# A change to a kernel

A Trainium2 kernel in Tile for eight cores. Each change is traced through the code before it is run; then its result is given, and at the end why.

## The inputs

From the reference program:

~~~python
kernel_name = 'mk_seq_postln_d1_jaxref_r4_5ff5ba'
~~~

The reference program's inputs, by name, type and shape, before any split over the cores:

~~~text
L0_attn_x: bfloat16 [4, 1024, 512]
L0_attn_wq: bfloat16 [512, 512]
L0_attn_bq: bfloat16 [512]
L0_attn_wk: bfloat16 [512, 512]
L0_attn_bk: bfloat16 [512]
L0_attn_wv: bfloat16 [512, 512]
L0_attn_bv: bfloat16 [512]
L0_attn_wo: bfloat16 [512, 512]
L0_attn_bo: bfloat16 [512]
L0_ffn_gate_w: bfloat16 [8, 512]
L0_ffn_w_gate: bfloat16 [8, 256, 512]
L0_ffn_w_up: bfloat16 [8, 256, 512]
L0_ffn_w_down: bfloat16 [8, 512, 256]
L0_ffn_sh_gate: bfloat16 [512, 512]
L0_ffn_sh_up: bfloat16 [512, 512]
L0_ffn_sh_down: bfloat16 [512, 512]
L0_ffn_se_gate_w: bfloat16 [1, 512]
~~~

## The kernel

This version passes the check below.

~~~python
import struct
import concourse.bass as bass
import concourse.tile as tile
from concourse import mybir
from concourse.kernels.custom_comms.mesh import tile_mesh_allgather_device
BF = mybir.dt.bfloat16
F32 = mybir.dt.float32
ACT = mybir.ActivationFunctionType
OP = mybir.AluOpType
AX = mybir.AxisListType
S_C = 3.2
SHIFT0 = 10.0
SAFE_LO, SAFE_HI = 1e-30, 1e30
MINUS1X2 = struct.unpack("<f", b"\x80\xbf\x80\xbf")[0]
def input_shard_spec():
    return {"L0_attn_x": (("core_a", "core_b"), None, None)}
def kernel(tc, ins, outs):
    nc = tc.nc
    out = outs[0]
    x = ins["L0_attn_x"][0]
    pid = nc.partition_id()
    half = pid % 2
    with (
        tc.sbuf_pool(name="w", bufs=1) as wp,
        tc.sbuf_pool(name="a", bufs=1) as ap_,
        tc.sbuf_pool(name="wk", bufs=2) as wk,
        tc.psum_pool(name="ps", bufs=2) as psS,
        tc.psum_pool(name="pm", bufs=2) as psM,
        tc.psum_pool(name="pv", bufs=1) as psV,
    ):
        with tc.block(name="main", schedule_with_timeline_sim=True):
            def mm():
                return psM.tile([128, 512], F32, name="mm", tag="mm")
            def loadT(name, src2d, k, rows):
                t = wp.tile([128, k, rows], BF, name=name)
                nc.sync.dma_start_transpose(out=t[:], in_=src2d)
                return t
            xT = ap_.tile([128, 4, 1024], BF, name="xT")
            x_own = x[bass.ds(half * 512, 512), :]
            x_oth = x[bass.ds((1 - half) * 512, 512), :]
            wqT = loadT("wqT", ins["L0_attn_wq"][:, :], 4, 512)
            nc.sync.dma_start_transpose(out=xT[:, :, 0:512], in_=x_own)
            wkT = loadT("wkT", ins["L0_attn_wk"][:, :], 4, 512)
            nc.sync.dma_start_transpose(out=xT[:, :, 512:1024], in_=x_oth)
            wvT = loadT("wvT", ins["L0_attn_wv"][:, :], 4, 512)
            woT = loadT("woT", ins["L0_attn_wo"][:, :], 4, 512)
            shgT = loadT("shgT", ins["L0_ffn_sh_gate"][:, :], 4, 512)
            shuT = loadT("shuT", ins["L0_ffn_sh_up"][:, :], 4, 512)
            shdT = loadT("shdT", ins["L0_ffn_sh_down"][:, :], 4, 512)
            wgT = loadT("wgT", ins["L0_ffn_w_gate"][:, :, :].flatten_outer_dims(), 4, 2048)
            wuT = loadT("wuT", ins["L0_ffn_w_up"][:, :, :].flatten_outer_dims(), 4, 2048)
            wdT = loadT("wdT", ins["L0_ffn_w_down"][:, :, :].flatten_outer_dims(), 2, 4096)
            bqT = wp.tile([128, 4], BF, name="bqT")
            bvT = wp.tile([128, 4], BF, name="bvT")
            with nc.allow_non_contiguous_dma(reason="512-element bias vectors"):
                nc.gpsimd.dma_start(out=bqT[:], in_=ins["L0_attn_bq"][:].rearrange("(j p) -> p j", p=128))
                nc.gpsimd.dma_start(out=bvT[:], in_=ins["L0_attn_bv"][:].rearrange("(j p) -> p j", p=128))
            bo = wp.tile([1, 512], BF, name="bo")
            nc.gpsimd.dma_start(out=bo[:], in_=ins["L0_attn_bo"][:].rearrange("(o c) -> o c", o=1))
            g9 = wp.tile([9, 512], BF, name="g9")
            nc.gpsimd.dma_start(out=g9[0:8, :], in_=ins["L0_ffn_gate_w"][:, :])
            nc.gpsimd.dma_start(out=g9[8:9, :], in_=ins["L0_ffn_se_gate_w"][:, :])
            xres = ap_.tile([128, 4, 512], BF, name="xres")
            nc.sync.dma_start(out=xres[:], in_=x_own.rearrange("(j p) c -> p j c", p=128))
            wz = wp.tile([128, 512], BF, name="wz")
            nc.vector.memset(wz[:], 0.0)
            pw = mm()
            for _ in range(16):
                nc.tensor.matmul(pw[:], lhsT=wz[:, 0:128], rhs=wz[:], start=True, stop=True)
            QA = ap_.tile([128, 4, 512], BF, name="QA")
            QB = ap_.tile([128, 4, 512], BF, name="QB")
            KA = ap_.tile([128, 4, 1024], BF, name="KA")
            KB = ap_.tile([128, 4, 1024], BF, name="KB")
            V = ap_.tile([128, 8, 16, 33], BF, name="V")
            warm = wp.tile([128, 1], F32, name="warm")
            nc.vector.memset(warm[:], 0.0)
            nc.scalar.activation(out=warm[:], in_=warm[:], func=ACT.Exp)
            mhalf = wp.tile([128, 1], F32, name="mhalf")
            nc.vector.memset(mhalf[:], -0.5)
            E = wp.tile([128, 128], BF, name="E")
            nc.vector.memset(E[:], 0.0)
            for src, dst in ((0, 32), (64, 96), (32, 0), (96, 64)):
                nc.vector.memset(E[src:src + 32, dst:dst + 1], S_C * S_C / 256.0)
            nc.vector.memset(V[:, :, :, 32:33], 1.0)
            for j0, j1 in ((0, 1), (1, 4)):
                for t, eng in ((KA, nc.vector), (KB, nc.gpsimd)):
                    for r in (32, 96):
                        eng.memset(t[r:r + 1, j0:j1, :].bitcast(F32), MINUS1X2)
            onesq = wp.tile([128, 128], BF, name="onesq")
            nc.vector.memset(onesq[:], 1.0)
            ones1 = wp.tile([1, 128], BF, name="ones1")
            nc.vector.memset(ones1[:], 1.0)
            identf = wp.tile([128, 128], F32, name="identf")
            ident = wp.tile([128, 128], BF, name="ident")
            nc.gpsimd.memset(identf[:], 0.0)
            nc.gpsimd.affine_select(out=identf[:], in_=identf[:], compare_op=OP.not_equal,
                                    fill=1.0, base=0, pattern=[[-1, 128]], channel_multiplier=1)
            nc.vector.tensor_copy(ident[:], identf[:])
            RS = 1.0 / 32.0 ** 0.5
            bqs = wp.tile([128, 4], F32, name="bqs")
            nc.vector.tensor_scalar(out=bqs[:], in0=bqT[:], scalar1=RS, scalar2=None, op0=OP.mult)
            ksum = ap_.tile([128, 4, 2], F32, name="ksum")
            kneg = ap_.tile([128, 4], F32, name="kneg")
            kss = ap_.tile([128, 4], F32, name="kss")
            Ejs, qsqs = {}, {}
            def k_proj(j):
                kr = wk.tile([128, 1024], BF, name="kraw")
                for hh in range(2):
                    p = mm()
                    for c in range(4):
                        nc.tensor.matmul(p[:], lhsT=wkT[:, c, j * 128:(j + 1) * 128],
                                         rhs=xT[:, c, hh * 512:(hh + 1) * 512],
                                         start=(c == 0), stop=(c == 3))
                    nc.scalar.activation(out=kr[:, hh * 512:(hh + 1) * 512], in_=p[:], func=ACT.Identity,
                                         accum_out=ksum[:, j, hh:hh + 1])
                nc.vector.tensor_scalar(out=kneg[:, j:j + 1], in0=ksum[:, j, 0:1], scalar1=ksum[:, j, 1:2],
                                        scalar2=-1.0 / 1024, op0=OP.add, op1=OP.mult)
                sqj = wk.tile([128, 256], BF, name="sqj")
                nc.scalar.activation(out=sqj[:], in_=kr[:, 0:256], func=ACT.Square,
                                     bias=kneg[:, j:j + 1], accum_out=kss[:, j:j + 1])
                Ej = wk.tile([128, 128], BF, name="Ej")
                nc.vector.tensor_scalar(out=Ej[:], in0=E[:], scalar1=kss[:, j:j + 1], scalar2=None, op0=OP.mult)
                for eng, dst, do, so in ((nc.vector, KA, 0, 0), (nc.vector, KA, 64, 64),
                                         (nc.vector, KB, 0, 32), (nc.vector, KB, 64, 96)):
                    eng.tensor_scalar(out=dst[do:do + 32, j, :], in0=kr[so:so + 32, :],
                                      scalar1=kneg[so:so + 32, j:j + 1], scalar2=None, op0=OP.add)
                Ejs[j] = Ej
            def k_shift(j):
                p2 = mm()
                nc.tensor.matmul(p2[:], lhsT=Ejs.pop(j)[:], rhs=qsqs.pop(j)[:], start=True, stop=True)
                sh = wk.tile([128, 512], F32, name="sh")
                nc.vector.tensor_scalar(out=sh[:].bitcast(mybir.dt.int32), in0=p2[:].bitcast(mybir.dt.int32),
                                        scalar1=0.5, scalar2=float(0x1FBD1DF5), op0=OP.mult, op1=OP.add)
                for dst, do, so in ((QA, 32, 32), (QA, 96, 96), (QB, 32, 0), (QB, 96, 64)):
                    nc.vector.tensor_scalar(out=dst[do:do + 1, j, :], in0=sh[so:so + 1, :], scalar1=SHIFT0,
                                            scalar2=None, op0=OP.add)
            def q_proj(j):
                p = mm()
                for c in range(4):
                    nc.tensor.matmul(p[:], lhsT=wqT[:, c, j * 128:(j + 1) * 128], rhs=xT[:, c, 0:512],
                                     start=(c == 0), stop=(c == 3))
                qr = wk.tile([128, 512], BF, name="qraw", bufs=4)
                nc.scalar.activation(out=qr[:], in_=p[:], func=ACT.Identity, bias=bqs[:, j:j + 1], scale=RS)
                qsq = wk.tile([128, 512], BF, name="qsq", bufs=4)
                nc.vector.tensor_tensor(out=qsq[:], in0=qr[:], in1=qr[:], op=OP.mult)
                qsqs[j] = qsq
                for dst, do, so in ((QA, 0, 0), (QA, 64, 64), (QB, 0, 32), (QB, 64, 96)):
                    nc.gpsimd.tensor_copy(dst[do:do + 32, j, :], qr[so:so + 32, :])
            def v_proj(kt, eng):
                p = mm()
                for c in range(4):
                    nc.tensor.matmul(p[:], lhsT=xT[:, c, kt * 128:(kt + 1) * 128], rhs=wvT[:, c, :],
                                     start=(c == 0), stop=(c == 3))
                src_ = p[:].rearrange("p (h d) -> p h d", d=32)
                if eng == "act":
                    nc.scalar.copy(V[:, kt, :, 0:32], src_)
                else:
                    nc.vector.tensor_copy(V[:, kt, :, 0:32], src_)
            xresb = xres
            gT = wp.tile([128, 4, 9], BF, name="gT")
            def late_setup():
                p = mm()
                for c in range(4):
                    nc.tensor.matmul(p[:], lhsT=bvT[:, c:c + 1].to_broadcast([128, 128]), rhs=woT[:, c, :],
                                     start=(c == 0), stop=False)
                nc.tensor.matmul(p[:], lhsT=ones1[:], rhs=bo[:], start=False, stop=True)
                bob = ap_.tile([128, 512], F32, name="bob")
                nc.vector.tensor_copy(bob[:], p[:])
                for j in range(4):
                    nc.gpsimd.tensor_tensor(out=xresb[:, j, :], in0=xres[:, j, :], in1=bob[:], op=OP.add)
                pg = psM.tile([128, 4, 16], BF, name="pg", tag="mm")
                for c in range(4):
                    nc.tensor.transpose(pg[:, c, 0:9], g9[:, c * 128:(c + 1) * 128], ident[0:9, 0:9])
                nc.vector.tensor_copy(gT[:], pg[:, :, 0:9])
            of = out[:, :, :].flatten_outer_dims().rearrange("(r q p) c -> p q r c", q=4, p=128)
            ctxs = {}
            pending = []
            pvs = {}
            rcs = ap_.tile([128, 4, 16], F32, name="rcs")
            def a_qk(q, j, ab):
                QX, KX = ((QA, KA), (QB, KB))[ab]
                Ps = []
                for kh in range(2):
                    s = psS.tile([128, 2, 4, 128], F32, name="s", tag="s")
                    for k4 in range(4):
                        kt = kh * 4 + k4
                        for hd in range(2):
                            nc.tensor.matmul(
                                s[:, hd, k4, :],
                                lhsT=KX[64 * hd:64 * hd + 33, j, kt * 128:(kt + 1) * 128],
                                rhs=QX[64 * hd:64 * hd + 33, j, q * 128:(q + 1) * 128],
                                start=True, stop=True)
                    P = wk.tile([128, 2, 4, 128], BF, name="P", bufs=6)
                    nc.scalar.activation(out=P[:], in_=s[:], func=ACT.Exp)
                    Ps.append(P)
                pending.append((q, j, ab, Ps))
            def a_pv():
                q, j, ab, Ps = pending.pop(0)
                pair = j // 2
                if j % 2 == 0 and ab == 0:
                    pvs[0] = psV.tile([128, 8, 33], F32, name="pvacc", tag="pvacc")
                pv = pvs[0]
                for kh in range(2):
                    for hd in range(2):
                        head = 4 * j + ab + 2 * hd
                        for k4 in range(4):
                            kt = kh * 4 + k4
                            nc.tensor.matmul(pv[:, head - 8 * pair, :], lhsT=Ps[kh][:, hd, k4, :],
                                             rhs=V[:, kt, head, :],
                                             start=(j % 2 == 0 and ab == 0 and kh == 0 and hd == 0 and k4 == 0),
                                             stop=(kt == 7), skip_group_check=True)
                if j % 2 == 1 and ab == 1:
                    if pair == 0:
                        ctxs[q] = wk.tile([128, 16, 32], BF, name="ctx", bufs=3)
                    rc = rcs[:, q, 8 * pair:8 * pair + 8]
                    nc.vector.reciprocal(rc, pv[:, :, 32])
                    nc.vector.tensor_tensor(
                        out=ctxs[q][:, 8 * pair:8 * pair + 8, :], in0=pv[:, :, 0:32],
                        in1=rc.unsqueeze(2).to_broadcast([128, 8, 32]), op=OP.mult)
            def layernorm(dst, src, parts=1):
                st = wk.tile([128, nc.vector.BN_STATS_DIM], F32, name="st")
                nc.vector.bn_stats(out=st[:], in_=src)
                mv = wk.tile([128, nc.vector.BN_AGGR_DIM], F32, name="mv")
                nc.vector.bn_aggr(out=mv[:], in_=st[:])
                rs = wk.tile([128, 1], F32, name="rs")
                nc.vector.tensor_scalar(out=rs[:], in0=mv[:, 1:2], scalar1=1e-5, scalar2=None, op0=OP.add)
                nc.gpsimd.tensor_tensor(out=rs[:], in0=rs[:], in1=mhalf[:], op=OP.pow)
                w = 512 // parts
                for i in range(parts):
                    nc.vector.tensor_scalar(out=dst[:, i * w:(i + 1) * w], in0=src[:, i * w:(i + 1) * w],
                                            scalar1=mv[:, 0:1], scalar2=rs[:],
                                            op0=OP.subtract, op1=OP.mult)
            def transpose4(src):
                pt = psM.tile([128, 4, 128], BF, name="pt", tag="mm")
                for c in range(4):
                    nc.tensor.transpose(pt[:, c, :], src[:, c * 128:(c + 1) * 128], ident[:])
                t = wk.tile([128, 4, 128], BF, name="tT", bufs=4)
                nc.vector.tensor_copy(t[:], pt[:])
                return t
            def ffn_head(q, st):
                cT = transpose4(ctxs.pop(q)[:].rearrange("p h d -> p (h d)"))
                yield
                po = mm()
                for c in range(4):
                    nc.tensor.matmul(po[:], lhsT=cT[:, c, :], rhs=woT[:, c, :], start=(c == 0), stop=(c == 3))
                x1 = wk.tile([128, 512], F32, name="x1")
                nc.vector.tensor_tensor(out=x1[:], in0=po[:], in1=xresb[:, q, :], op=OP.add)
                x2 = wk.tile([128, 512], BF, name="x2")
                layernorm(x2[:], x1[:])
                yield
                x2T = transpose4(x2[:])
                yield
                pr = mm()
                for c in range(4):
                    nc.tensor.matmul(pr[:, 0:9], lhsT=x2T[:, c, :], rhs=gT[:, c, :], start=(c == 0), stop=(c == 3))
                sc = wk.tile([128, 9], F32, name="sc")
                nc.vector.tensor_copy(sc[:], pr[:, 0:9])
                top = wk.tile([128, 8], F32, name="top")
                nc.vector.max(top[:], sc[:, 0:8])
                nm = wk.tile([128, 1], F32, name="nm")
                nc.vector.tensor_scalar(out=nm[:], in0=top[:, 0:1], scalar1=-1.0, scalar2=None, op0=OP.mult)
                ex = wk.tile([128, 8], F32, name="ex")
                nc.scalar.activation(out=ex[:], in_=sc[:, 0:8], func=ACT.Exp, bias=nm[:])
                sg = wk.tile([128, 1], F32, name="sg")
                nc.scalar.activation(out=sg[:], in_=sc[:, 8:9], func=ACT.Tanh, scale=0.5)
                exm = wk.tile([128, 8], F32, name="exm")
                ssum = wk.tile([128, 1], F32, name="ssum")
                nc.vector.scalar_tensor_tensor(out=exm[:], in0=sc[:, 0:8], scalar=top[:, 1:2], in1=ex[:],
                                               op0=OP.is_ge, op1=OP.mult, accum_out=ssum[:])
                nc.vector.reciprocal(ssum[:], ssum[:])
                comb = wk.tile([128, 9], BF, name="comb")
                nc.vector.tensor_scalar(out=comb[:, 0:8], in0=exm[:], scalar1=ssum[:], scalar2=0.5,
                                        op0=OP.mult, op1=OP.mult)
                nc.vector.tensor_scalar(out=comb[:, 8:9], in0=sg[:], scalar1=0.25, scalar2=0.25,
                                        op0=OP.mult, op1=OP.add)
                st["x2"], st["x2T"], st["comb"] = x2, x2T, comb
                yield
                combB = wk.tile([128, 9, 128], BF, name="combB")
                for g0, n in ((5, 4), (1, 4), (0, 1)):
                    pb = mm()
                    for e in range(n):
                        nc.tensor.matmul(pb[:, e * 128:(e + 1) * 128],
                                         lhsT=comb[:, g0 + e:g0 + e + 1].to_broadcast([128, 128]),
                                         rhs=ident[:], start=(e == 0), stop=(e == n - 1), skip_group_check=True)
                    nc.vector.tensor_copy(combB[:, g0:g0 + n, :],
                                          pb[:, 0:n * 128].rearrange("p (e t) -> p e t", t=128))
                st["combB"] = combB
            def ffn_groups(q, st):
                x2T, combB = st["x2T"], st["combB"]
                y = psV.tile([128, 512], F32, name="y", tag="y")
                groups = [(8, 0), (8, 1)] + [(e, 0) for e in range(7, -1, -1)]
                hs = []
                def down(i, last):
                    e, k, h = hs[i]
                    for ht in range(2):
                        rhs = wdT[:, ht, e * 512:(e + 1) * 512] if e < 8 else shdT[:, 2 * k + ht, :]
                        nc.tensor.matmul(y[:], lhsT=h[:, ht, :], rhs=rhs,
                                         start=(i == 0 and ht == 0 and not tail), stop=(last and ht == 1))
                tail = q == 3
                lag = 2 if tail else 1
                if tail:
                    nc.tensor.matmul(y[:], lhsT=ident[:], rhs=st["x2"][:], start=True, stop=False)
                for i, (e, k) in enumerate(groups):
                    if i % 2 and (tail or (q == 2 and i >= 3)):
                        gu2 = psS.tile([128, 2, 2, 2, 128], F32, name="gu2", tag="s")
                        gu = gu2[:, 0]
                    else:
                        gu = psM.tile([128, 2, 2, 128], F32, name="gu", tag="mm")
                    for w, src in enumerate((wgT, wuT) if e < 8 else (shgT, shuT)):
                        base = e * 256 if e < 8 else k * 256
                        for ht in range(2):
                            for c in range(4):
                                nc.tensor.matmul(gu[:, w, ht, :],
                                                 lhsT=src[:, c, base + ht * 128: base + (ht + 1) * 128],
                                                 rhs=x2T[:, c, :], start=(w == 0 and c == 0 and ht == 0),
                                                 stop=(c == 3), skip_group_check=True)
                    th = wk.tile([128, 2, 128], BF, name="th", bufs=3)
                    nc.scalar.activation(out=th[:], in_=gu[:, 0], func=ACT.Tanh, scale=0.5)
                    a = wk.tile([128, 2, 128], BF, name="a_", bufs=3)
                    nc.vector.scalar_tensor_tensor(out=a[:], in0=th[:], scalar=1.0, in1=gu[:, 0],
                                                   op0=OP.add, op1=OP.mult)
                    b = wk.tile([128, 2, 128], BF, name="b_", bufs=3)
                    nc.vector.tensor_tensor(out=b[:], in0=a[:], in1=gu[:, 1], op=OP.mult)
                    h = wk.tile([128, 2, 128], BF, name="h_", bufs=3)
                    nc.vector.tensor_tensor(out=h[:], in0=b[:],
                                            in1=combB[:, e:e + 1, :].to_broadcast([128, 2, 128]), op=OP.mult)
                    hs.append((e, k, h))
                    if i >= lag:
                        down(i - lag, False)
                    yield
                for i in range(len(groups) - lag, len(groups)):
                    down(i, i == len(groups) - 1)
                mine = wk.tile([128, 512], BF, name="mine")
                if tail:
                    layernorm(mine[:], y[:], parts=2)
                else:
                    z = wk.tile([128, 512], F32, name="z")
                    nc.vector.tensor_tensor(out=z[:], in0=y[:], in1=st["x2"][:], op=OP.add)
                    layernorm(mine[:], z[:])
                parts = 2 if tail else 1
                w = 512 // parts
                every = wk.tile([128, parts, 8, w], BF, name="every")
                with tc.collective(replica_groups=[list(range(8))], shared_outs=[every[:]], sems=parts) as cc:
                    for i in range(parts):
                        cc.remote_dma_broadcast_einops(every[:, i], mine[:, i * w:(i + 1) * w],
                                                       remote_sem=cc.sems[i], repeat="R p f -> S p R f")
                    for i in range(parts):
                        cc.wait_inc(cc.sems[i], 16, acquire=[every[:, i]])
                for i in range(parts):
                    nc.sync.dma_start(out=of[:, q, :, i * w:(i + 1) * w], in_=every[:, i])
            def V2(*kts):
                for kt in kts:
                    v_proj(kt, "act" if kt % 2 else "dve")
            for j in range(4):
                q_proj(j)
            k_proj(0)
            V2(0)
            k_shift(0)
            k_proj(1)
            astep = [0]
            def A():
                n = astep[0]
                if n >= 32:
                    if pending:
                        a_pv()
                    return False
                astep[0] += 1
                q, r = divmod(n, 8)
                a_qk(q, r // 2, r % 2)
                return True
            A()
            V2(1, 2)
            k_shift(1)
            A()
            V2(3, 4)
            k_proj(2)
            A()
            V2(5, 6, 7)
            k_shift(2)
            a_pv()
            A()
            a_pv()
            k_proj(3)
            a_pv()
            A()
            k_shift(3)
            a_pv()
            for _ in range(3):
                A()
                a_pv()
            late_setup()
            def check_rows():
                ok1 = ap_.tile([128, 64], F32, name="ok1")
                okc = ap_.tile([128, 1], F32, name="okc")
                r = rcs[:].rearrange("p q h -> p (q h)")
                nc.vector.tensor_scalar(out=ok1[:], in0=r, scalar1=SAFE_LO, scalar2=None, op0=OP.is_ge)
                nc.vector.scalar_tensor_tensor(out=ok1[:], in0=r, scalar=SAFE_HI, in1=ok1[:],
                                               op0=OP.is_le, op1=OP.mult, accum_out=okc[:])
                okb = ap_.tile([128, 1], BF, name="okb")
                nc.vector.tensor_scalar(out=okb[:], in0=okc[:], scalar1=63.5, scalar2=None, op0=OP.is_ge)
                p = mm()
                nc.tensor.matmul(p[:, 0:1], lhsT=onesq[:], rhs=okb[:], start=True, stop=True)
                oks = ap_.tile([128, 16], BF, name="oks")
                nc.vector.tensor_scalar(out=oks[:], in0=p[:, 0:1].to_broadcast([128, 16]), scalar1=127.5,
                                        scalar2=None, op0=OP.is_ge)
                oka = ap_.tile([128, 8, 16], BF, name="oka")
                tile_mesh_allgather_device(tc, oka[:], oks[:], "R p f -> S p R f",
                                           replica_groups=[list(range(8))])
                okf = ap_.tile([1, 1], F32, name="okf")
                nc.vector.reduce_sum(out=okf[:], in_=oka[0:1, :, 0], axis=AX.X)
                oki = ap_.tile([1, 1], mybir.dt.int32, name="oki")
                nc.vector.tensor_copy(oki[:], okf[:])
                return oki
            sts = [{} for _ in range(4)]
            heads = [ffn_head(q, sts[q]) for q in range(4)]
            groups = [ffn_groups(q, sts[q]) for q in range(4)]
            def go(gens):
                while gens:
                    try:
                        next(gens[0])
                        return True
                    except StopIteration:
                        gens.pop(0)
                        return True
                return False
            hq, gq, gopen = [], [], 0
            credit = 0.0
            n = 0
            oki = None
            while len(groups) or gq or hq:
                step = astep[0]
                more = A()
                if n >= 1 and n % 8 == 1 and heads:
                    hq.append(heads.pop(0))
                if go(hq) is False and len(sts) and len(heads) + len(groups) < 8:
                    pass
                credit += 1.3
                if n % 8 == 7 and groups and n > 0:
                    gq.append(groups.pop(0))
                if credit >= 1 and gq:
                    go(gq)
                    credit -= 1
                if pending and (len(pending) > 1 or not more):
                    a_pv()
                while credit >= 1 and gq:
                    go(gq)
                    credit -= 1
                if not gq:
                    credit = min(credit, 1.0)
                n += 1
                if not more and not pending and oki is None:
                    oki = check_rows()
        nok = nc.values_load(oki[0:1, 0:1], min_val=0, max_val=8)
        with tc.If(nok < 8):
            for t in (QA, QB):
                for r in (32, 96):
                    nc.vector.memset(t[r:r + 1, :, :], 0.0)
            for q in range(4):
                for j in range(4):
                    for ab, (QX, KX) in enumerate(((QA, KA), (QB, KB))):
                        sel = wk.tile([128, 128], BF, name="sel")
                        nc.vector.memset(sel[:], 0.0)
                        for hd in range(2):
                            mx = wk.tile([128, 2], F32, name="mx")
                            for kh in range(2):
                                p = mm()
                                nc.tensor.matmul(p[:], lhsT=QX[64 * hd:64 * hd + 33, j, q * 128:(q + 1) * 128],
                                                 rhs=KX[64 * hd:64 * hd + 33, j, kh * 512:(kh + 1) * 512],
                                                 start=True, stop=True)
                                nc.vector.reduce_max(out=mx[:, kh:kh + 1], in_=p[:], axis=AX.X)
                            col = 64 * hd + 32
                            nc.vector.tensor_tensor(out=sel[:, col:col + 1], in0=mx[:, 0:1], in1=mx[:, 1:2],
                                                    op=OP.max)
                        p = mm()
                        nc.tensor.matmul(p[:, 0:128], lhsT=sel[:], rhs=ident[:], start=True, stop=True)
                        for r in (32, 96):
                            nc.vector.tensor_copy(QX[r:r + 1, j, q * 128:(q + 1) * 128], p[r:r + 1, 0:128])
            for q in range(4):
                for n in range(8):
                    a_qk(q, n // 2, n % 2)
                    a_pv()
                st = {}
                for _ in ffn_head(q, st):
                    pass
                for _ in ffn_groups(q, st):
                    pass
~~~

## The check

Each version is built for the chip and then run in the instruction-level simulator with its race detector on. The run must end, and the outputs must be finite and agree with the reference within bounds. A version can fail by a data race, a semaphore race, a deadlock, NaN or inf, wrong values, a read of memory that it has not written, or a refusal by the build. The simulator fills memory that was never written with NaN and refuses most reads of bytes that still belong to an earlier tile. Tile gives a tile its slot at its first write; tiles of one tag take their slots in the order in which the code first writes them, while other ready work may be reordered; a deadlock over slots is found when the kernel is built.

## Change 1, to the kernel above

~~~diff
--- before.py
+++ after.py
@@ -435,7 +435,7 @@
                 if go(hq) is False and len(sts) and len(heads) + len(groups) < 8:
                     pass
                 credit += 1.3
-                if n % 8 == 7 and groups and n > 0:
+                if n % 8 == 5 and groups and n > 8:
                     gq.append(groups.pop(0))
                 if credit >= 1 and gq:
                     go(gq)
~~~

### Trace

1. The diff has one hunk, in the main emission loop. `if n % 8 == 7 and groups and n > 0` becomes `if n % 8 == 5 and groups and n > 8`. It moves the trips at which `ffn_groups(q)` joins `gq`. No shape, bank, semaphore or index is altered. What moves is the code order of the `ffn_groups` work against the `ffn_head` work, and so the lifetimes of `x2`, `tT`, `combB` (pool `wk`) and the order inside PSUM tag "mm".

2. New trips. Before: n = 7, 15, 23, 31. After: n = 13, 21, 29, 37. Heads still start at n = 1, 9, 17, 25. Eight `A()` calls and seven `a_pv()` calls precede the loop, so unit 7 is pending on entry and is emitted at n=0.

3. Does a group read `st["combB"]` before its head sets it? `ffn_head` has four yields, so five `go(hq)` calls finish it: head 0 at n=1..5, head 1 at 9..13, head 2 at 17..21, head 3 at 25..29. Groups 0 to 3 join `gq` at 13, 21, 29, 37, each after its own head. Closed.

4. Does the loop still end, and is `oki` set? `A()` emits units 8..31 at n=0..23. At n=24 it returns False after the last `a_pv()`, and `check_rows()` runs. `groups` stays non-empty until n=37, so the loop goes on until group 3 is done. Closed.

5. Credit arithmetic for group 0. With `gq` empty, `credit = min(credit, 1.0)`, so credit is 1.0 before n=13.
 n=13: 2.3, steps 1 and 2, leaves 0.3.
 n=14: step 3, 0.6. n=15: step 4, 0.9.
 n=16: 2.2, steps 5 and 6, 0.2.
 n=17: step 7, 0.5. n=18: step 8, 0.8.
 n=19: 2.1, steps 9 and 10.
 Step k emits group index k-1, so step 9 is i=8, and step 10 holds the final `down` and the `z` add that reads `st["x2"]`. In the passing code the same run starts at n=7 and ends at n=13.

6. Slots of `x2`: `x2 = wk.tile([128, 512], BF, name="x2")` has the pool's two slots. Head 0 writes x2[0] at n=2 and head 1 writes x2[1] at n=10. Head 2's second step, at n=18, first writes x2[2] through `layernorm(x2[:], x1[:])`. At that point x2[0] is still owed the read `in0=y[:], in1=st["x2"][:]` from n=19, and x2[1] is owed one by group 1, which starts at n=21. Both slots are live. In the old order x2[0] was finished at n=13, before n=18.

7. Can the late reader of x2[0] run ahead while x2[2] waits? Ready work may be reordered, so a late position in the code alone does not stop it. Its prerequisites decide. `z` needs all of `y`, whose last pieces are `down(8, True)`, which needs h of i=8, which needs the `gu` of i=8. For q=0, `gu = psM.tile(..., tag="mm")`.

8. What precedes that `gu` in tag "mm"? At n=19 `go(hq)` is called before `go(gq)`. It runs head 2's third step, `x2T = transpose4(x2[:])`, whose `pt = psM.tile([128, 4, 128], BF, name="pt", tag="mm")` is first written by `nc.tensor.transpose(pt[:, c, :], src[...])` with src = x2[2]. Tiles of one tag are first written in code order, so `gu` of i=8 cannot be written before this `pt`.

9. The chain: `pt` waits for x2[2]; x2[2] waits for the slot of x2[0] (x2[1]'s goes later still); x2[0] waits for `z`; `z` waits for `y`; `y` waits for `gu` i=8; `gu` waits for `pt` in tag order. This is a cycle. No data is missing; it is purely a slot wait.

10. Could another slot open it? The `bufs=2` of `wk` applies, as `x2` passes no `bufs` of its own. Rounding in credit does not help, since step 9 comes at n=19 or later, and the head's third step is emitted earlier in that trip.

11. Remaining tags, briefly. `tT` has four slots: the fifth and sixth tiles, at n=17 and n=19, find cT0 and cT1 already consumed. `combB` of head 2 comes at n=21, after group 0's end in code. Neither adds an earlier fault.

12. Weighing: the cycle of step 9 rests on first-write order within "mm" and on two `x2` slots, and holds on every schedule. It would be met when the kernel is built, before any value could go wrong. The forecast is a deadlock over slots.

Verdict before the run: it deadlocks (chance of passing: 4 in 100).

### Result

The version deadlocked.

~~~text
concourse.bass_interp.DeadlockException: Deadlock detected!
Tile x2_1808 (needed by I-1816, InstTensorScalarPtr from kernel.py::230) is waiting for a slot of tag 'x2' (without tag= or offset=, a tile's tag is its name) of pool 'wk' (bufs=2); all of that tag's slots are held by x2_1241, x2_862.
If the tiles on a line above must be live at the same time, raise bufs= for their tag or give some of them another tag.
Core 0, ins I-1883, InstMatmult from kernel.py::236 deadlocked waiting for instruction I-1816, InstTensorScalarPtr from kernel.py::230 to complete in instruction I-1883
Core 0, ins I-1884, InstMatmult from kernel.py::236 deadlocked waiting for instruction I-1816, InstTensorScalarPtr from kernel.py::230 to complete in instruction I-1884
Core 0, ins I-1884, InstMatmult from kernel.py::236 deadlocked waiting for instruction I-1883, InstMatmult from kernel.py::236 to start in instruction I-1884
Core 0, ins I-1885, InstMatmult from kernel.py::236 deadlocked waiting for instruction I-1883, InstMatmult from kernel.py::236 to start in instruction I-1885
Core 0, ins I-1886, InstMatmult from kernel.py::236 deadlocked waiting for instructi
~~~

## Trying a fix

Step 9 of the trace already found the cycle. The message matches it: `x2_1808`, written by I-1816 (line 230, `layernorm`), is x2[2]; `x2_1241` and `x2_862`, x2[1] and x2[0], hold both slots. I-1883 to I-1885 (line 236, `transpose4`) write its `pt`. The rest is cut. A third `x2` slot is needed.

~~~diff
--- before.py
+++ after.py
@@ -246,5 +246,5 @@
                 x1 = wk.tile([128, 512], F32, name="x1")
                 nc.vector.tensor_tensor(out=x1[:], in0=po[:], in1=xresb[:, q, :], op=OP.add)
-                x2 = wk.tile([128, 512], BF, name="x2")
+                x2 = wk.tile([128, 512], BF, name="x2", bufs=3)
                 layernorm(x2[:], x1[:])
                 yield
~~~

x2[2] at n=18 takes the third slot; x2[3] at n=26 reuses that of x2[0], read last at n=19. `combB` stays at two live: the third comes at n=21, the fourth at n=29, after groups ending at 19 and 27. `tT` has four slots. The slot costs 1024 bytes per partition; the printed tiles total about 209,200 of about 212,800. The remaining risk is unprinted collective scratch or a hidden slot wait, which looks small. Chance of passing: 90 in 100.

The patched version passed the check.

The pass confirms that a third `x2` slot cures the fault. The changed starts stay; 1024 bytes per partition go, and nothing ran on a chip. The forecast miscounts: "read last at n=19" is n=20, and "groups ending at 19 and 27" are 20 and 29. The conclusions stand, since `combB` is last read at n=19 and n=28, before the writes at n=21 and n=29. The printed tiles, the third `x2` slot included, add up to about 209,500 bytes without padding, not 209,200, which is still below about 212,800. No other place needs mending.

## Why change 1 failed

The deciding rule is first-write order per tag, stated with the check, together with `bufs=2` of `wk`. It made the `gu` tiles that lead to the reader of x2[0] wait behind head 2's `pt`, which itself waited for a slot. Before the change group 0 started at n=7 and emitted its `z` add at n=14, ahead of head 2's `x2` at n=18.

On a chip. The build stops while the instructions are being ordered, so no program exists and nothing reaches a chip.

The trace in hindsight. The forecast before the run was right, but steps 5, 6 and 7 miscount. `groups` holds ten entries and the generator yields after each, so it takes eleven steps: step 10 is i=9, and the last `down`, which is `down(9, True)` and not `down(8, True)`, comes with the `z` add in step 11. That is n=20, not n=19, and n=14, not n=13, in the first version. The cycle stands, because the `gu` tiles of i=8 and i=9 are both behind `pt`. Steps 8 and 9 decided it, with step 6's finding that both `x2` slots are live at n=18. The message confirms the two holders, the waiting tile and the blocked matmuls; it is cut off before any line on `gu`, so that link rests on the code. The patched version shows that no second fault was hidden behind the first for this check.

To carry over. When a change moves where interleaved generators start, count for each tag, at a new tile's first write in the code, the earlier tiles that still have a reader to come. Where they fill `bufs`, ask whether every one of them has a reader that depends on the new tile, for instance through data, through another slot wait or through the order of first writes in this or any other tag.
